# A change to a kernel

A Trainium2 kernel in raw Bass. Each change is traced through the code before it is run; then its result is given, and at the end why.

## The inputs

The reference program's inputs, by name, type and shape:

~~~text
x: float32 [16, 256, 256]
ctx_1024: float32 [16, 256, 256]
L0_attn_ln_w: float32 [256]
L0_attn_ln_b: float32 [256]
L0_attn_w_q: float32 [256, 256]
L0_attn_w_kv: float32 [256, 512]
L0_attn_w_o: float32 [256, 256]
L0_attn_theta: float32 []
L0_xattn_mlp_weight: float32 [1, 512]
L0_xattn_mlp_bias: float32 [1]
L0_ffn_gate_w: float32 [16, 256]
L0_ffn_w_gate: float32 [16, 256, 128]
L0_ffn_w_up: float32 [16, 256, 128]
L0_ffn_w_down: float32 [16, 128, 256]
L0_ffn_ws_gate: float32 [256, 128]
L0_ffn_ws_up: float32 [256, 128]
L0_ffn_ws_down: float32 [128, 256]
~~~

## The kernel

This version passes the check below. Parts that the changes do not touch are left out, as marked.

~~~python
from contextlib import ExitStack
import numpy as np
import concourse.bass as bass
from concourse import mybir
F32 = mybir.dt.float32
F32R = mybir.dt.float32r
F16 = mybir.dt.float16
BF16 = mybir.dt.bfloat16
I32 = mybir.dt.int32
U32 = mybir.dt.uint32
ALU = mybir.AluOpType
ACT = mybir.ActivationFunctionType
AX = mybir.AxisListType
P = 128
NB, T, D = 16, 256, 256
TT = T // P
KD = D // P
HEADS, HD = 16, 16
GROUPS = 4
HPG = HEADS // GROUPS
E, M, TOPK = 16, 128, 2
NTOK = NB * T
# ... lines 23 to 27 left out
SLOTS = (NTOK * TOPK) // P + E
NULLS = SLOTS - (NTOK * TOPK) // P
# ... lines 30 to 32 left out
EARLY = 16
assert EARLY * P <= PLANNED * T * TOPK - E * (P - 1)
SKIP_ROW = 1 << 20
WE = KD * 2 * M + D
# ... lines 37 to 49 left out
def build(nc, x, ctx_in, ln_w, ln_b, w_q, w_kv, w_o, theta, mlp_w, mlp_b,
          gate_wT, w_gate, w_up, w_down, ws_gate, ws_up, ws_down, out):
    with ExitStack() as ctx:
        def sb(name, shape, dt=F32):
            return ctx.enter_context(nc.sbuf_tensor(name, shape, dt))
        def under(name, shape, dt=F32):
            with nc.sbuf_tensor(name, shape, dt) as t:
# ... lines 57 to 62 left out
        with nc.sbuf_tensor("acc_start", [P, fronts], F32):
            with nc.sbuf_tensor("wqk_hi", [P, KD, 2 * D], F32R) as wqk_hi:
                with nc.sbuf_tensor("wv_hi", [P, KD, D], F32R) as wv_hi:
# ... lines 66 to 69 left out
        wv_w_lo = under("wv_w_lo", [P, KD, D], F32R)
# ... lines 71 to 73 left out
        wsgu_lo = under("wsgu_lo", [P, KD, 2 * M], F32R)
        wsgu = sb("wsgu", [P, KD, 2 * M])
        wo_hi = sb("wo_hi", [P, KD, D], F32R)
        wsgu_hi = sb("wsgu_hi", [P, KD, 2 * M], F32R)
# ... lines 78 to 82 left out
        wex = sb("wex", [P, E * WE])
# ... lines 84 to 89 left out
        identf = sb("identf", [P, P])
# ... lines 91 to 93 left out
        onesf = sb("onesf", [P, E])
# ... lines 95 to 120 left out
        xn = sb("xn", [P, TT, D])
        hT_hi = sb("hT_hi", [P, KD, T], F32R)
        hT_lo = sb("hT_lo", [P, KD, T], F32R)
# ... lines 124 to 132 left out
        vpair = sb("vpair", [P, HEADS, 32])
        vsum = sb("vsum", [P, GROUPS])
        oT = sb("oT", [P, GROUPS, T])
# ... lines 136 to 170 left out
        before = sb("before", [P, E])
# ... lines 172 to 179 left out
        XRING, YRING = 8, 4
        sq_flat = sq[:, :, :, :, :].rearrange("p a b c d -> p (a b c d)")
        vaug_flat = vaug[:, :, :, :, :].rearrange("p a b c d -> p (a b c d)")
        at = XRING * ROW
        xs = sq_flat[:, 0:at].rearrange("p (r w) -> p r w", r=XRING)
        exT = sq_flat[:, at:at + 2 * D].rearrange("p (r k t) -> p r k t", r=2, k=KD)
        at += 2 * D
        esg = sq_flat[:, at:at + 2 * M].rearrange("p (r m) -> p r m", r=2)
        at += 2 * M
        ehd = sq_flat[:, at:at + 2 * M].rearrange("p (r m) -> p r m", r=2)
        at += 2 * M
        ehT = sq_flat[:, at:at + 2 * P].rearrange("p (r m) -> p r m", r=2)
# ... lines 192 to 196 left out
        bank = [ctx.enter_context(nc.psum_tensor(f"bank{i}", [P, 512], F32)) for i in range(8)]
        PVB, FB, B6, B7 = 4, 5, 6, 7
# ... lines 199 to 216 left out
        xn_ok = sem("xn_ok")
        tx_ps = sem("tx_ps")
# ... lines 219 to 224 left out
        wlo_ok = sem("wlo_ok")
        qk_ps = sem("qk_ps")
        ro_ok = sem("ro_ok")
# ... lines 228 to 230 left out
        v_ps = sem("v_ps")
        v_ok = sem("v_ok")
        tqk_ps = sem("tqk_ps")
        qkT_ok = sem("qkT_ok")
        vp_ok = sem("vp_ok")
        c_ps = sem("c_ps")
        c_ok = sem("c_ok")
# ... lines 238 to 274 left out
        xs_in = [sem(f"xs_in{r}") for r in range(XRING)]
        etx_ps = sem("etx_ps")
        exT_ok = sem("exT_ok")
        gu_ps = sem("gu_ps")
        esg_ok = sem("esg_ok")
        ehd_ok = sem("ehd_ok")
        etd_ps = sem("etd_ps")
        ehT_ok = sem("ehT_ok")
        edn_ps = sem("edn_ps")
        ys_ok = sem("ys_ok")
# ... lines 285 to 291 left out
        def wait(eng, s, value):
            if not (isinstance(value, int) and value <= 0):
                eng.wait_ge(s, value)
        def wait_first(eng, s, value):
            wait(eng, s, value)
            if not isinstance(value, int):
                eng.sem_inc(passed[eng.engine], 1)
        def num(b):
            return b[0] * 2 + b[1]
# ... lines 301 to 311 left out
        def early(step, lo, hi):
            for n in range(lo, hi):
                step(n, n % XRING, None)
        def late(eng, step):
            with eng.Fori(EARLY // XRING, SLOTS // XRING) as m:
                for c in range(XRING):
                    step(m * XRING + c, c, m)
            for n in range(SLOTS, SLOTS + 3):
                step(n, n - SLOTS, None)
        def last_attended(b):
            return b is not None and isinstance(b[0], int) and b == LAST
        def read_plan(eng, at, count, top):
            return nc.values_load_multi_w_load_instructions(
                plan_i[0:1, bass.ds(at, count)], engines=[eng.engine], min_val=0, max_val=top,
                skip_runtime_bounds_check_because="the plan clamps the expert, and an expert's tiles end within its rows")[1]
        xv = x.rearrange("b (t p) d -> b p t d", p=P)
        cv = ctx_in.rearrange("b (t p) d -> b p t d", p=P)
        def first(b):
            return b is not None and isinstance(b[0], int) and b == (0, 0)
        @block.sync
        def _(sp):
            def load_x(j, b):
                wait(sp, xn_ok, j - 1)
                sp.dma_start(xa[:, b[1], :, :], xv[bass.ds(j, 1), :, :, :].rearrange("o p t d -> p (o t) d")).then_inc(xa_in[b[1]], 16)
            def load_back(j, b):
                wait(sp, h3_ok, j - 1)
                sp.dma_start(xb[:, b[1], :, :], xv[bass.ds(j, 1), :, :, :].rearrange("o p t d -> p (o t) d")).then_inc(xb_in[b[1]], 16)
                sp.dma_start(cx[:, b[1], :, :], cv[bass.ds(j, 1), :, :, :].rearrange("o p t d -> p (o t) d")).then_inc(cx_in[b[1]], 16)
# ... lines 340 to 348 left out
            sp.dma_start(wsgu[:, :, 0:M], ws_gate.rearrange("(k p) m -> p k m", p=P)).then_inc(ws_in, 16)
            sp.dma_start(wsgu[:, :, M:2 * M], ws_up.rearrange("(k p) m -> p k m", p=P)).then_inc(ws_in, 16)
# ... lines 351 to 361 left out
            def load_slot(n, c, m):
                if isinstance(n, int) and n >= SLOTS:
                    return
                if c == 0:
                    first_rows[:] = read_plan(sp, n, XRING, XROWS - P)
                q = n // YRING if isinstance(n, int) else m * 2 + c // YRING
                wait(sp, ys_out[c % YRING], (q - 1) * 16)
                sp.dma_start(xs[:, c, :], disp[bass.ds(first_rows[c], P), :]).then_inc(xs_in[c], 16)
# ... lines 370 to 372 left out
            sp.wait_ge(pv_ps, GROUPS * NB)
            early(load_slot, 0, EARLY)
# ... lines 375 to 380 left out
            for r in range(YRING):
                sp.wait_ge(ys_out[r], 16 * SLOTS // YRING)
# ... lines 383 to 385 left out
            with sp.Fori(0, NTILES // CRING - 1) as m:
                for r in range(CRING):
                    sp.wait_ge(fin_ok, m * CRING + r + 1)
                    sp.dma_start(ypair[:, r, :], yv[bass.ds((m * CRING + r + CRING) * P, P), :]).then_inc(yp_in[r], 16)
            sp.wait_ge(out_done, 16 * NTILES)
        @block.gpsimd
        def _(pool):
            pool.memset(identf[:, :], 0.0).then_inc(c_pool, 1)
# ... lines 394 to 396 left out
            pool.affine_select(out=identf[:, :], in_=identf[:, :], compare_op=ALU.not_equal, fill=1.0,
# ... lines 398 to 414 left out
            def rotate(j, t):
                pool.wait_ge(ro_ok, 2 * j + t + 1)
                wait(pool, stk_ok, 6 * j + 3 * t - 5)
                pool.tensor_tensor(rot[:, t, :], rt1[:, :], rt2[:, :], ALU.add).then_inc(rot_ok, 1)
            pool.wait_ge(c_dve, 1)
            def scatter(j, p):
# ... lines 421 to 427 left out
                for t in range(TT):
                    for k in range(TOPK):
                        i = t * TOPK + k
                        pool.indirect_dma_start(
                            disp, bass.IndirectOffsetOnAxis(ap=posi[:, p, i:i + 1].bitcast(U32), axis=0),
                            rows[k][:, p, t, :], None).then_inc(sent[p], 16)
            def step(att, back, front, nxt):
                if front:
                    rotate(num(front), 0)
                if back:
                    power(1, num(back), 1.0, EPS)
                if front:
                    rotate(num(front), 1)
                if back:
                    power(2, num(back), 1.0, EPS)
                if front:
                    j, p = num(front), front[1]
                    pool.wait_ge(v_ok, j + 1)
                    wait(pool, c_ps, j)
                    pool.tensor_tensor(vpair[:, :, 0:HD], vaug[:, p, 0, :, 0:HD], vaug[:, p, 1, :, 0:HD], ALU.add).then_inc(vp_ok, 1)
                if nxt:
                    power(0, num(nxt), 1.0 + EPS, EPS * EPS)
                if back:
                    j, p = num(back), back[1]
                    scatter(j, p)
            def send(n, c, m):
                if isinstance(n, int) and n < 3:
                    return
                wait_first(pool, ys_ok, n - 2)
                r, y = (c - 3) % XRING, (c - 3) % YRING
                pool.indirect_dma_start(
                    yexp, bass.IndirectOffsetOnAxis(ap=xs[:, r, D:D + 1].bitcast(U32), axis=0),
# ... lines 460 to 475 left out
            for i in range(FDMAS):
                pool.indirect_dma_start(
                    words, bass.IndirectOffsetOnAxis(ap=frow[:, i:i + 1].bitcast(U32), axis=0),
                    fzero[:, :, :].rearrange("p r w -> p (r w)"), None).then_inc(fill_in, 16)
            early(send, 10, EARLY)
            late(pool, send)
        @block.scalar
        def _(act):
# ... lines 484 to 497 left out
            high(wv_in, 16, wv_hi, wv_w)
            def load_experts():
                we = wex[:, :].rearrange("p (e n) -> p e n", e=E)
                for k in range(KD):
                    at = k * 2 * M
                    act.dma_start(we[:, :, at:at + M], w_gate[:, k * P:(k + 1) * P, :].rearrange("e p m -> p e m")).then_inc(wE_in, 16)
                    act.dma_start(we[:, :, at + M:at + 2 * M], w_up[:, k * P:(k + 1) * P, :].rearrange("e p m -> p e m")).then_inc(wE_in, 16)
                act.dma_start(we[:, :, KD * 2 * M:WE], w_down.rearrange("e p n -> p e n")).then_inc(wE_in, 16)
# ... lines 506 to 509 left out
            def squares(j, a):
                act.wait_ge(s_ps, 8 * j + a + 1)
                g = a // 2
                wait(act, pv_ps, GROUPS * j + g - 1)
# ... lines 514 to 518 left out
            def attended(j, b, h):
                act.wait_ge(pv_ps, GROUPS * j + 2 * h + 2)
                if h == 0:
                    act.wait_ge(c_ok, j + 1)
                    wait(act, to_ps, TT * j)
# ... lines 524 to 527 left out
            def high_part(j, t):
                act.wait_ge(rot_ok, 2 * j + t + 1)
                wait(act, tqk_ps, 4 * j + 2 * t - 2)
                act.activation(stack[:, t, :, 0, :], rot[:, t, :].rearrange("p (h d) -> p h d", d=HD),
                               ACT.Copy).then_inc(hi_ok, 1)
            def keep_wvT(jb):
                act.wait_ge(tw_ps, jb + 1)
                wait(act, wo_ps, jb)
                act.activation(wvT_hi[:, :, :].rearrange("p k (t c) -> p t k c", t=TT),
                               bank[B6][:, :].rearrange("p (t k c) -> p t k c", t=TT, k=KD), ACT.Copy).then_inc(wvTh_ok, 1)
            def keep_h3T(jb):
                act.wait_ge(th_ps, jb + 1)
                wait(act, sh_ps, jb)
                act.activation(h3T_hi[:, :, :].rearrange("p k (t c) -> p t k c", t=TT),
                               bank[B7][:, :].rearrange("p (t k c) -> p t k c", t=TT, k=KD), ACT.Copy).then_inc(h3Th_ok, 1)
            def sigmoids(jb):
                act.wait_ge(ga_ps, jb + 1)
                wait(act, ra_ok, 15 * jb)
                act.activation(score[:, :, :].rearrange("p t e -> p (t e)"), bank[B6][:, 0:TT * E], ACT.Sigmoid).then_inc(sco_ok, 1)
                act.wait_ge(sh_ps, jb + 1)
                wait(act, hid_ok, 2 * jb)
                act.activation(sgT[:, :], bank[B7][:, 0:T], ACT.Sigmoid).then_inc(sg_ok, 1)
            def step(att, back, front, nxt):
                ja = num(att) if att else None
                if att:
                    squares(ja, 0)
                if front:
                    jf = num(front)
                    act.wait_ge(tx_ps, jf + 1)
                    wait(act, v_ps, jf)
                    act.activation(hT_hi[:, :, :].rearrange("p k (t c) -> p t k c", t=TT),
                                   bank[FB][:, :].rearrange("p (t k c) -> p t k c", t=TT, k=KD), ACT.Copy).then_inc(hTh_ok, 1)
                if first(att):
# ... lines 561 to 564 left out
                if back:
                    jb = num(back)
                    keep_wvT(jb)
                if att:
                    squares(ja, 1)
                if front:
                    high_part(jf, 0)
                if att:
                    squares(ja, 2)
                    squares(ja, 3)
                if front:
                    high_part(jf, 1)
                    act.wait_ge(v_ps, jf + 1)
                    wait(act, pv_ps, GROUPS * (jf - 1))
                    act.activation(vaug[:, front[1], :, :, 0:HD].rearrange("p t h d -> p (t h) d"),
                                   bank[FB][:, :].rearrange("p (a d) -> p a d", d=HD), ACT.Copy).then_inc(v_ok, 1)
                if att:
                    squares(ja, 4)
                    squares(ja, 5)
                    attended(ja, att, 0)
                    squares(ja, 6)
                if back:
                    keep_h3T(jb)
                if att:
                    squares(ja, 7)
                if back:
                    sigmoids(jb)
                if att:
                    attended(ja, att, 1)
            def expert(n, c, m):
                small = isinstance(n, int)
                if not small or n < SLOTS:
                    act.wait_ge(etx_ps, n + 1)
                    if not small or n >= 2:
                        act.wait_ge(gu_ps, n - 1)
                    act.activation(exT[:, c % 2, :, :].rearrange("p k t -> p (k t)"), bank[c % 2][:, 0:D], ACT.Copy).then_inc(exT_ok, 1)
                if not small or 1 <= n <= SLOTS:
                    r = (c - 1) % 2
                    act.wait_ge(gu_ps, n)
                    if not small or n >= 3:
                        act.wait_ge(ehd_ok, n - 2)
                    act.activation(esg[:, r, :], bank[2 + r][:, 0:M], ACT.Silu).then_inc(esg_ok, 1)
            pipeline(act, step)
            keep_wvT(NB - 1)
            act.wait_ge(pv_ps, GROUPS * NB)
            early(expert, 0, 6)
            keep_h3T(NB - 1)
            early(expert, 6, 7)
            sigmoids(NB - 1)
            early(expert, 7, EARLY)
            late(act, expert)
            with act.Fori(0, NTILES) as m:
                act.wait_ge(fin_ok, m + 1)
                act.dma_start(out.rearrange("b t d -> (b t) d")[bass.ds(m * P, P), :],
                              acc[:, bass.ds(m * D, D)]).then_inc(out_done, 16)
        @block.vector
        def _(dve):
# ... lines 622 to 625 left out
            dve.memset(onesf[:, :], 1.0)
            dve.memset(vaug[:, :, :, :, HD + 1:32].rearrange("p a t h d -> p (a t h) d"), 0.0)
            dve.memset(vaug[:, :, :, :, HD:HD + 1].rearrange("p a t h d -> p (a t h) d"), 1.0)
            dve.memset(vpair[:, :, HD + 1:32], 0.0)
            dve.memset(vpair[:, :, HD:HD + 1], float(TT))
# ... lines 631 to 680 left out
            def low(count, lo, src, hi):
                dve.wait_ge(whi_ok, count)
                dve.tensor_tensor(lo[:, :, :], src[:, :, :], hi[:, :, :].bitcast(F32), ALU.subtract).then_inc(wlo_ok, 1)
            def low_rows(j, ok, free, done, lo, hi, b):
                dve.wait_ge(ok, j + 1)
                wait(dve, free, j)
# ... lines 687 to 691 left out
            def low_hT(j):
                low_rows(j, hTh_ok, v_ps, hT_ok, hT_lo, hT_hi, FB)
# ... lines 694 to 703 left out
            def rope(j, t):
                dve.wait_ge(qk_ps, 2 * j + t + 1)
                if t == 0 and isinstance(j, int) and j == 0:
                    dve.wait_ge(c_act, 4)
                wait(dve, rot_ok, 2 * j + t)
                src = bank[FB][:, :].rearrange("p (h d c) -> p h d c", d=HD // 2, c=2)
                swapped = bass.AP(src.tensor, src.offset + 1, [list(src.ap[0]), [HD, 2 * HEADS], [2, HD // 2], [-1, 2]])
# ... lines 711 to 713 left out
                dve.tensor_tensor(dst[1], swapped, sinr[:, t, :, :].unsqueeze(1).to_broadcast(shape), ALU.mult).then_inc(ro_ok, 1)
            def low_part(j, t):
                dve.wait_ge(hi_ok, 2 * j + t + 1)
                wait(dve, tqk_ps, 4 * j + 2 * t - 2)
# ... lines 718 to 722 left out
                back_to_front = bass.AP(kk.tensor, kk.offset + 3 * HD, [list(kk.ap[0]), [4 * HD, HEADS], [-2 * HD, 2], [1, HD]])
                dve.tensor_copy(back_to_front, kk[:, :, 0:4:2, :]).then_inc(stk_ok, 1)
            def keep_T(j, b, t, which):
                dve.wait_ge(tqk_ps, 4 * j + 2 * t + which + 1)
                if t == 0:
                    wait(dve, s_ps, 8 * (j - 1))
                dst = (qT, kT)[which]
                dve.tensor_copy(dst[:, b[1], :, t * P:(t + 1) * P],
                                bank[FB][:, :].bitcast(F16).rearrange("p (a c) -> p a c", c=P)).then_inc(qkT_ok, 1)
# ... lines 732 to 736 left out
            def plan_slots(b, start):
# ... lines 738 to 749 left out
                then(dve.tensor_tensor_scan(cum[:, :], onesf[:, :], ntl[:, :], float(start), ALU.mult, ALU.add))
                then(dve.tensor_scalar(le[:, :], cum[:, :], sidx[:, 0:1], None, ALU.is_le))
                if start:
                    early(expert, 10, 11)
# ... lines 754 to 763 left out
                dve.tensor_scalar(plan[:, 5:6], plan[:, 0:1], float(E - 1), float(WE), ALU.min, ALU.mult).then_inc(pcol_ok, 1)
                then(dve.tensor_scalar(plan[:, 3:4], plan[:, 0:1], float(EROWS), None, ALU.mult))
                dve.scalar_tensor_tensor(plan[:, 4:5], plan[:, 2:3], float(P), plan[:, 3:4], ALU.mult, ALU.add).then_inc(pcol_ok, 1)
                if not start:
                    then(dve.tensor_tensor(before[:, :], cum[:, :], ntl[:, :], ALU.subtract))
                    then(dve.tensor_scalar(before[:, :], before[:, :], float(EARLY), None, ALU.min))
                    then(dve.tensor_scalar(taken[:, :], cum[:, :], float(EARLY), None, ALU.min))
# ... lines 771 to 776 left out
            def divide(jb, pb):
                for t in range(TT):
# ... lines 779 to 782 left out
                    wait(dve, tw_ps, jb)
                    dve.tensor_tensor(wv[:, t, :].rearrange("p (h d) -> p h d", d=HD), o[:, :, 0:HD],
                                      rec[:, t, :].unsqueeze(2).to_broadcast([P, HEADS, HD]), ALU.mult).then_inc(wv_ok, 1)
            def project_context(jb, pb):
                if isinstance(jb, int) and jb == 0:
                    dve.wait_ge(ws_in, 16 * WLOADS)
                dve.wait_ge(cx_in[pb], halves[0] * 16 + 16)
                wait(dve, e_ps, jb)
# ... lines 791 to 817 left out
            def norm_three(jb, pb):
                dve.wait_ge(rr[2], 2 * jb + 2)
                wait(dve, sent[pb], halves[0] * (16 * TT * TOPK))
# ... lines 821 to 874 left out
            def keep_acc(jb, pb):
                dve.wait_ge(null_in, 16)
                dve.wait_ge(dn_ps, jb + 1)
                dve.tensor_tensor(acc[:, bass.ds(jb * (TT * D), TT * D)], bank[B7][:, :],
                                  x1[:, :, :].rearrange("p t d -> p (t d)"), ALU.add).then_inc(acc_ok, 1)
            def step(att, back, front, nxt):
                if back:
                    jb, pb = num(back), back[1]
                    halves[0] = back[0]
                    divide(jb, pb)
                if first(front):
                    low(1, wqk_lo, wqk, wqk_hi)
                    low(2, wv_w_lo, wv_w, wv_hi)
                if first(back):
# ... lines 889 to 891 left out
                if front:
                    low_hT(num(front))
                if back:
                    project_context(jb, pb)
                    low_wvT(jb)
                if last_attended(att):
                    plan_slots(FB, 0)
                if front:
                    jf, pf = num(front), front[1]
                    rope(jf, 0)
                if back:
                    residual_one(jb, pb)
                if last_attended(att):
                    keep_plan(FB, 0, EARLY)
                if front:
                    rope(jf, 1)
                if back:
                    residual_two(jb, pb)
                if front:
                    low_part(jf, 0)
                if back:
                    norm_three(jb, pb)
                if front:
                    keep_T(jf, front, 0, 0)
                    low_part(jf, 1)
                if back:
                    low_h3T(jb)
                if front:
                    keep_T(jf, front, 0, 1)
                if nxt:
                    jn, pn = num(nxt), nxt[1]
                    dve.wait_ge(xa_in[pn], nxt[0] * 16 + 16)
                    norm_stats(0, jn, xa[:, pn, :, :])
                if back:
                    top_experts(jb, pb)
                if nxt:
                    dve.wait_ge(rr[0], 2 * jn + 2)
                    wait(dve, tx_ps, jn)
                    if first(nxt):
                        dve.wait_ge(ln_in, 32)
                    for t in range(TT):
                        last = dve.scalar_tensor_tensor(xn[:, t, :], xa[:, pn, t, :], mv[:, 0, t, 0:1], lnw_r[:, :],
# ... lines 934 to 936 left out
                    for t in range(TT):
                        last = dve.scalar_tensor_tensor(xn[:, t, :], xn[:, t, :], rstd[:, 0, t:t + 1], lnb_r[:, :],
                                                        ALU.mult, ALU.add)
                    last.then_inc(xn_ok, 1)
                if front:
                    keep_T(jf, front, 1, 0)
                if back:
                    hidden(jb, pb)
                if front:
                    keep_T(jf, front, 1, 1)
                if back:
                    positions(jb, pb)
                    keep_acc(jb, pb)
                if front:
                    dve.wait_ge(c_ps, jf + 1)
                    wait(dve, o_ok, 2 * jf)
                    dve.tensor_copy(vsum[:, :], bank[FB][:, 0:GROUPS]).then_inc(c_ok, 1)
            def expert(n, c, m):
                small = isinstance(n, int)
                if not small or 1 <= n <= SLOTS:
                    r = (c - 1) % 2
                    dve.wait_ge(esg_ok, n)
                    if not small or n >= 3:
                        dve.wait_ge(etd_ps, n - 2)
                    dve.tensor_tensor(ehd[:, r, :], bank[2 + r][:, M:2 * M], esg[:, r, :], ALU.mult).then_inc(ehd_ok, 1)
                if not small or 2 <= n <= SLOTS + 1:
                    r = (c - 2) % 2
                    dve.wait_ge(etd_ps, n - 1)
                    if not small or n >= 4:
                        dve.wait_ge(edn_ps, n - 3)
                    dve.tensor_copy(ehT[:, r, :], bank[4 if small and n < EARLY else 4 + r][:, 0:P]).then_inc(ehT_ok, 1)
                if not small or n >= 3:
                    r, y = (c - 3) % XRING, (c - 3) % YRING
                    q = (n - 3) // YRING if small else m * 2 + (c - 3) // YRING
                    dve.wait_ge(edn_ps, n - 2)
                    wait(dve, ys_out[y], q * 16)
                    dve.tensor_scalar(ys[:, y, :], bank[5 if small and n < EARLY else 6 + r % 2][:, 0:D], xs[:, r, D + 1:D + 2], None, ALU.mult).then_inc(ys_ok, 1)
# ... lines 974 to 979 left out
            early(expert, 0, 2)
            residual_one(j, p)
            early(expert, 2, 4)
            residual_two(j, p)
            early(expert, 4, 6)
            norm_three(j, p)
            low_h3T(j)
            early(expert, 6, 7)
            top_experts(j, p)
            early(expert, 7, 8)
            hidden(j, p)
            positions(j, p)
            early(expert, 8, 9)
            keep_acc(j, p)
            early(expert, 9, 10)
            plan_slots(B6, EARLY)
            early(expert, 11, 12)
            keep_plan(B6, EARLY, P)
            early(expert, 12, EARLY)
            late(dve, expert)
            with dve.Fori(0, NTILES // CRING) as m:
                for r in range(CRING):
                    dve.wait_ge(yp_in[r], m * 16 + 16)
                    a = acc[:, bass.ds((m * CRING + r) * D, D)]
# ... lines 1004 to 1007 left out
        def _(pe):
            pe.wait_ge(c_pool, 6)
            pe.wait_ge(c_dve, 2)
            def product(dst, rows_hi, rows_lo, cols_hi, cols_lo, start, stop):
                pe.matmul(dst, rows_hi, cols_hi, start=start, stop=False)
                pe.matmul(dst, rows_hi, cols_lo, start=False, stop=False)
                return pe.matmul(dst, rows_lo, cols_hi, start=False, stop=stop)
            def scores(j, b, a):
                wait(pe, sq_ok, 8 * j + a - 1)
                if a == 0:
                    pe.wait_ge(qkT_ok, 4 * j + 4)
                for h in range(2):
                    for kt in range(TT):
                        lo = 64 * h
                        last = pe.matmul(bank[2 * (a % 2) + h][:, kt * T:(kt + 1) * T],
                                         kT[lo:lo + 64, b[1], a, kt * P:(kt + 1) * P],
                                         qT[lo:lo + 64, b[1], a, :], start=True, stop=True)
                last.then_inc(s_ps, 1)
            def weighted(j, b, g):
                pe.wait_ge(sq_ok, 8 * j + 2 * g + 2)
                if g % 2 == 0:
                    wait(pe, o_ok, 2 * j + g // 2)
                for kt in range(TT):
                    for h in range(HPG):
                        head = HPG * g + h
                        last = pe.matmul(bank[PVB][32 * h:32 * h + 32, (g % 2) * T:(g % 2 + 1) * T],
                                         vaug[:, b[1], kt, head, :], sq[:, (head // 2) % 4, head % 2, kt, :],
                                         start=(kt == 0), stop=(kt == TT - 1))
                last.then_inc(pv_ps, 1)
            def project_qk(j, t):
                if t == 0:
                    if isinstance(j, int) and j == 0:
                        pe.wait_ge(wlo_ok, 1)
                    pe.wait_ge(hT_ok, j + 1)
                else:
                    pe.wait_ge(ro_ok, 2 * j + 1)
                for k in range(KD):
                    tok = slice(t * P, (t + 1) * P)
                    last = product(bank[FB][:, :], hT_hi[:, k, tok], hT_lo[:, k, tok], wqk_hi[:, k, :], wqk_lo[:, k, :],
                                   k == 0, k == KD - 1)
                last.then_inc(qk_ps, 1)
            def transpose_qk(j, t, which):
                if which == 0:
                    pe.wait_ge(stk_ok, 6 * j + 3 * t + 3)
                if t == 0 and which == 0:
                    pe.wait_ge(v_ok, j + 1)
                else:
                    pe.wait_ge(qkT_ok, 4 * j + 2 * t + which)
                dst = bank[FB][:, :].bitcast(F16)
                for a in range(HEADS // 2):
                    h = which * HEADS + 2 * a
                    last = pe.transpose(dst[:, a * P:(a + 1) * P],
                                        stack[:, t, h:h + 2, :, :].rearrange("p h s d -> p (h s d)"), identh[:, :])
                last.then_inc(tqk_ps, 1)
            def transpose_out(jb, pb):
                for t in range(TT):
                    pe.wait_ge(o_ok, 2 * jb + 2)
                    if t == 0:
                        wait(pe, rb_ok, 6 * jb)
                    else:
                        wait(pe, acc_ok, jb)
                    for g in range(GROUPS):
                        last = pe.transpose(bank[(B6, B7)[t]][:, g * P:(g + 1) * P], oT[:, g, t * P:(t + 1) * P], identf[:, :])
                    last.then_inc(to_ps, 1)
            def transpose_wv(jb, pb):
                pe.wait_ge(wv_ok, TT * jb + TT)
                for t in range(TT):
                    for k in range(KD):
                        last = pe.transpose(bank[B6][:, (t * KD + k) * P:(t * KD + k + 1) * P], wv[:, t, k * P:(k + 1) * P], identf[:, :])
                last.then_inc(tw_ps, 1)
            def project_out(jb, pb):
                if isinstance(jb, int) and jb == 0:
                    pe.wait_ge(wlo_ok, 5)
                    pe.wait_ge(ws_in, 16 * WLOADS)
                pe.wait_ge(wvT_ok, jb + 1)
                for t in range(TT):
                    for k in range(KD):
                        tok = slice(t * P, (t + 1) * P)
                        last = product(bank[B7][:, t * D:(t + 1) * D], wvT_hi[:, k, tok], wvT_lo[:, k, tok], wo_hi[:, k, :],
                                       wo_lo[:, k, :], k == 0, k == KD - 1)
                last.then_inc(wo_ps, 1)
            def spread_context(jb, pb):
                pe.wait_ge(enc_ok, 2 * jb + 2)
                for t in range(TT):
                    last = pe.matmul(bank[B6][:, t * P:(t + 1) * P], enc[:, t:t + 1].to_broadcast([P, P]), identf[:, :],
                                     start=True, stop=True)
                last.then_inc(e_ps, 1)
            def transpose_rows(jb, pb):
                pe.wait_ge(h3_ok, jb + 1)
                for t in range(TT):
                    for k in range(KD):
# ... lines 1099 to 1105 stand in the diff
                        tok = slice(t * P, (t + 1) * P)
# ... lines 1107 to 1112 stand in the diff
                        last = product(bank[B7][:, s * T:(s + 1) * T], wsgu_hi[:, k, col], wsgu_lo[:, k, col],
                                       h3T_hi[:, k, :], h3T_lo[:, k, :], k == 0, k == KD - 1)
                last.then_inc(sh_ps, 1)
            def rank(jb, pb):
                pe.wait_ge(ra_ok, 15 * jb + 10)
                pe.wait_ge(sco_ok, jb + 1)
                for t in range(TT):
                    dst = bank[B6][:, t * E:(t + 1) * E]
                    pe.matmul(dst, tri[:, :], chosen[:, t, :], start=True, stop=False)
                    for s in range(t):
                        pe.matmul(dst, onesb[:, :], chosen[:, s, :], start=False, stop=False)
                    last = pe.matmul(dst, onesb[:, :], seen[:, :], start=False, stop=True)
                last.then_inc(rk_ps, 1)
            def shared_down(jb, pb):
                pe.wait_ge(hid_ok, 2 * jb + 2)
                for t in range(TT):
                    last = pe.matmul(bank[B7][:, t * D:(t + 1) * D], hidT[:, t * P:(t + 1) * P], wsd[:, :], start=True, stop=True)
                last.then_inc(dn_ps, 1)
            def count_tokens(b, batches):
                pe.wait_ge(rb_ok, 6 * batches)
                pe.matmul(bank[b][:, 0:E], onesb[:, :], seen[:, :], start=True, stop=True).then_inc(cnt_ps, 1)
            def transpose_plan(b, value):
                pe.wait_ge(pcol_ok, value)
# ... lines 1136 to 1164 stand in the diff
                    project_out(jb, pb)
                    spread_context(jb, pb)
                if last_attended(att):
                    transpose_plan(FB, 2)
                if front:
# ... lines 1170 to 1191 stand in the diff
                if att:
                    scores(ja, att, 6)
                if back:
                    transpose_rows(jb, pb)
                if front:
# ... lines 1197 to 1263 stand in the diff
            transpose_wv(j, p)
            pe.wait_ge(sq_ok, 8 * NB)
            pe.wait_ge(plan_ok, 2)
            pe.wait_ge(wE_in, 16 * 5)
            early(expert, 0, 2)
            project_out(j, p)
            spread_context(j, p)
# ... lines 1271 to 1277 stand in the diff
            shared_down(j, p)
            early(expert, 9, 10)
            count_tokens(B6, NB)
            early(expert, 10, 12)
            transpose_plan(B6, 4)
            early(expert, 12, EARLY)
            pe.wait_ge(plan_ok, 4)
            pe.wait_ge(acc_ok, NB)
            pe.wait_ge(ehT_ok, EARLY - 2)
            pe.wait_ge(ys_ok, EARLY - 3)
            late(pe, expert)
_INS = ["x", "ctx_1024", "L0_attn_ln_w", "L0_attn_ln_b", "L0_attn_w_q", "L0_attn_w_kv", "L0_attn_w_o", "L0_attn_theta",
        "L0_xattn_mlp_weight", "L0_xattn_mlp_bias", "L0_ffn_gate_w", "L0_ffn_w_gate", "L0_ffn_w_up", "L0_ffn_w_down",
        "L0_ffn_ws_gate", "L0_ffn_ws_up", "L0_ffn_ws_down"]
def kernel(**inputs):
    import concourse.bacc as bacc
    from concourse.bass_utils import run_bass_kernel_spmd
    nc = bacc.Bacc("TRN2", target_bir_lowering=False, num_devices=1)
    arrays, args = {}, []
    for name in _INS:
        a = np.ascontiguousarray(inputs[name])
        if name == "L0_attn_theta":
            a = a.reshape(1)
        if name == "L0_ffn_gate_w":
            a = np.ascontiguousarray(a.T)
        arrays[f"in_{name}"] = a
        args.append(nc.dram_tensor(f"in_{name}", a.shape, mybir.dt.from_np(a.dtype), kind="ExternalInput").ap())
    args.append(nc.dram_tensor("out_0", (NB, T, D), F32, kind="ExternalOutput").ap())
    build(nc, *args)
    r = run_bass_kernel_spmd(nc, [arrays], core_ids=[0])
    return r.results[0]["out_0"]
~~~

## The check

Each version is built for the chip and then run in the instruction-level simulator with its race detector on. The run must end, and the outputs must be finite and agree with the reference within bounds. A version can fail by a data race, a semaphore race, a deadlock, NaN or inf, wrong values, a read of memory that it has not written, or a refusal by the build. The simulator fills memory that was never written with NaN and refuses most reads of bytes that still belong to an earlier tile.

## Change 1, to the kernel above

~~~diff
--- before.py
+++ after.py
@@ -1099,7 +1099,7 @@
                         last = pe.transpose(bank[B7][:, (t * KD + k) * P:(t * KD + k + 1) * P],
                                             rows[0][:, pb, t, k * P:(k + 1) * P], identf[:, :])
                 last.then_inc(th_ps, 1)
-            def gate_and_shared(jb, pb):
+            def gate(jb, pb):
                 pe.wait_ge(h3T_ok, jb + 1)
                 for t in range(TT):
                     for k in range(KD):
@@ -1107,6 +1107,7 @@
                         last = product(bank[B6][:, t * E:(t + 1) * E], h3T_hi[:, k, tok], h3T_lo[:, k, tok], gwT_hi[:, k, :],
                                        gwT_lo[:, k, :], k == 0, k == KD - 1)
                 last.then_inc(ga_ps, 1)
+            def shared_in(jb, pb):
                 for s in range(2):
                     for k in range(KD):
                         col = slice(s * M, (s + 1) * M)
@@ -1136,29 +1137,89 @@
                 for i in range(2):
                     last = pe.matmul(bank[b][0:1, i * P:(i + 1) * P], plan[:, 4 + i:5 + i], identf[:, :], start=True, stop=True)
                 last.then_inc(plan_ps, 1)
+            def project_v(jf):
+                if isinstance(jf, int) and jf == 0:
+                    pe.wait_ge(wlo_ok, 2)
+                pe.wait_ge(ro_ok, 2 * jf + 2)
+                for t in range(TT):
+                    for k in range(KD):
+                        tok = slice(t * P, (t + 1) * P)
+                        last = product(bank[FB][:, t * D:(t + 1) * D], hT_hi[:, k, tok], hT_lo[:, k, tok], wv_hi[:, k, :],
+                                       wv_w_lo[:, k, :], k == 0, k == KD - 1)
+                last.then_inc(v_ps, 1)
+            def transpose_xn(jf):
+                pe.wait_ge(xn_ok, jf + 1)
+                wait(pe, c_ok, jf)
+                for t in range(TT):
+                    for k in range(KD):
+                        last = pe.transpose(bank[FB][:, (t * KD + k) * P:(t * KD + k + 1) * P], xn[:, t, k * P:(k + 1) * P], identf[:, :])
+                last.then_inc(tx_ps, 1)
+            def sum_v(jf):
+                pe.wait_ge(qkT_ok, 4 * jf + 4)
+                pe.wait_ge(vp_ok, jf + 1)
+                for g in range(GROUPS):
+                    last = pe.matmul(bank[FB][:, g:g + 1],
+                                     vpair[:, HPG * g:HPG * g + HPG, :].rearrange("p h d -> p (h d)"),
+                                     onesf[:, 0:1], start=True, stop=True)
+                last.then_inc(c_ps, 1)
+        columns = []
+        def expert(n, c, m):
+            small = isinstance(n, int)
+            if c == 0:
+                columns[:] = read_plan(pe, n + P, 4 + XRING if not small or n < SLOTS else 4, (E - 1) * WE)
+            if not small or n < SLOTS:
+                q = n // XRING + 1 if small else m + 1
+                pe.wait_ge(xs_in[c], q * 16)
+                if not small or n >= 2:
+                    pe.wait_ge(exT_ok, n - 1)
+                for k in range(KD):
+                    last = pe.transpose(bank[c % 2][:, k * P:(k + 1) * P], xs[:, c, k * P:(k + 1) * P], identf[:, :])
+                last.then_inc(etx_ps, 1)
+            if not small or 1 <= n <= SLOTS:
+                r = (c - 1) % 2
+                w = columns[c + 3]
+                pe.wait_ge(exT_ok, n)
+                if not small or n >= 3:
+                    pe.wait_ge(ehd_ok, n - 2)
+                for k in range(KD):
+                    last = pe.matmul(bank[2 + r][:, 0:2 * M], exT[:, r, k, :], wex[:, bass.ds(w + k * 2 * M, 2 * M)],
+                                     start=(k == 0), stop=(k == KD - 1))
+                last.then_inc(gu_ps, 1)
+            if not small or 2 <= n <= SLOTS + 1:
+                r = (c - 2) % 2
+                pe.wait_ge(ehd_ok, n - 1)
+                if small and 3 <= n < EARLY:
+                    pe.wait_ge(ehT_ok, n - 2)
+                elif not small or n >= EARLY:
+                    pe.wait_ge(ehT_ok, n - 3)
+                pe.transpose(bank[4 if small and n < EARLY else 4 + r][:, 0:P], ehd[:, r, :], identf[:, :]).then_inc(etd_ps, 1)
+            if not small or n >= 3:
+                r = (c - 3) % 2
+                w = columns[c + 1]
+                pe.wait_ge(ehT_ok, n - 2)
+                if small and 4 <= n < EARLY:
+                    pe.wait_ge(ys_ok, n - 3)
+                elif not small or n >= EARLY:
+                    pe.wait_ge(ys_ok, n - 4)
+                pe.matmul(bank[5 if small and n < EARLY else 6 + r][:, 0:D], ehT[:, r, :], wex[:, bass.ds(w + KD * 2 * M, D)], start=True, stop=True).then_inc(edn_ps, 1)
             def step(att, back, front, nxt):
                 ja = num(att) if att else None
+                jb, pb = (num(back), back[1]) if back else (None, None)
+                jf = num(front) if front else None
                 if att:
                     scores(ja, att, 0)
                     scores(ja, att, 1)
                 if back:
-                    jb, pb = num(back), back[1]
                     transpose_out(jb, pb)
                 if last_attended(att):
                     pe.wait_ge(c_ok, NB)
                     count_tokens(FB, PLANNED)
                 if front:
-                    jf, pf = num(front), front[1]
-                    pe.wait_ge(xn_ok, jf + 1)
-                    wait(pe, c_ok, jf)
-                    for t in range(TT):
-                        for k in range(KD):
-                            last = pe.transpose(bank[FB][:, (t * KD + k) * P:(t * KD + k + 1) * P], xn[:, t, k * P:(k + 1) * P], identf[:, :])
-                    last.then_inc(tx_ps, 1)
-                if back:
-                    transpose_wv(jb, pb)
+                    transpose_xn(jf)
                 if att:
                     scores(ja, att, 2)
+                if back:
+                    transpose_wv(jb, pb)
                 if front:
                     project_qk(jf, 0)
                 if back:
@@ -1170,22 +1231,12 @@
                     project_qk(jf, 1)
                 if att:
                     scores(ja, att, 3)
+                    weighted(ja, att, 0)
+                    scores(ja, att, 4)
+                if front:
+                    project_v(jf)
                 if att:
-                    weighted(ja, att, 0)
-                if front:
-                    if first(front):
-                        pe.wait_ge(wlo_ok, 2)
-                    pe.wait_ge(ro_ok, 2 * jf + 2)
-                    for t in range(TT):
-                        for k in range(KD):
-                            tok = slice(t * P, (t + 1) * P)
-                            last = product(bank[FB][:, t * D:(t + 1) * D], hT_hi[:, k, tok], hT_lo[:, k, tok], wv_hi[:, k, :],
-                                           wv_w_lo[:, k, :], k == 0, k == KD - 1)
-                    last.then_inc(v_ps, 1)
-                if att:
-                    scores(ja, att, 4)
                     scores(ja, att, 5)
-                if att:
                     weighted(ja, att, 1)
                 if front:
                     transpose_qk(jf, 0, 0)
@@ -1197,67 +1248,22 @@
                     transpose_qk(jf, 0, 1)
                 if att:
                     scores(ja, att, 7)
-                if back:
-                    gate_and_shared(jb, pb)
-                if att:
                     weighted(ja, att, 2)
-                if front:
-                    transpose_qk(jf, 1, 0)
+                if back:
+                    gate(jb, pb)
                 if att:
                     weighted(ja, att, 3)
                 if front:
+                    transpose_qk(jf, 1, 0)
+                if back:
+                    shared_in(jb, pb)
+                if front:
                     transpose_qk(jf, 1, 1)
                 if back:
                     rank(jb, pb)
                     shared_down(jb, pb)
                 if front:
-                    pe.wait_ge(qkT_ok, 4 * jf + 4)
-                    pe.wait_ge(vp_ok, jf + 1)
-                    for g in range(GROUPS):
-                        last = pe.matmul(bank[FB][:, g:g + 1],
-                                         vpair[:, HPG * g:HPG * g + HPG, :].rearrange("p h d -> p (h d)"),
-                                         onesf[:, 0:1], start=True, stop=True)
-                    last.then_inc(c_ps, 1)
-            columns = []
-            def expert(n, c, m):
-                small = isinstance(n, int)
-                if c == 0:
-                    columns[:] = read_plan(pe, n + P, 4 + XRING if not small or n < SLOTS else 4, (E - 1) * WE)
-                if not small or n < SLOTS:
-                    q = n // XRING + 1 if small else m + 1
-                    pe.wait_ge(xs_in[c], q * 16)
-                    if not small or n >= 2:
-                        pe.wait_ge(exT_ok, n - 1)
-                    for k in range(KD):
-                        last = pe.transpose(bank[c % 2][:, k * P:(k + 1) * P], xs[:, c, k * P:(k + 1) * P], identf[:, :])
-                    last.then_inc(etx_ps, 1)
-                if not small or 1 <= n <= SLOTS:
-                    r = (c - 1) % 2
-                    w = columns[c + 3]
-                    pe.wait_ge(exT_ok, n)
-                    if not small or n >= 3:
-                        pe.wait_ge(ehd_ok, n - 2)
-                    for k in range(KD):
-                        last = pe.matmul(bank[2 + r][:, 0:2 * M], exT[:, r, k, :], wex[:, bass.ds(w + k * 2 * M, 2 * M)],
-                                         start=(k == 0), stop=(k == KD - 1))
-                    last.then_inc(gu_ps, 1)
-                if not small or 2 <= n <= SLOTS + 1:
-                    r = (c - 2) % 2
-                    pe.wait_ge(ehd_ok, n - 1)
-                    if small and 3 <= n < EARLY:
-                        pe.wait_ge(ehT_ok, n - 2)
-                    elif not small or n >= EARLY:
-                        pe.wait_ge(ehT_ok, n - 3)
-                    pe.transpose(bank[4 if small and n < EARLY else 4 + r][:, 0:P], ehd[:, r, :], identf[:, :]).then_inc(etd_ps, 1)
-                if not small or n >= 3:
-                    r = (c - 3) % 2
-                    w = columns[c + 1]
-                    pe.wait_ge(ehT_ok, n - 2)
-                    if small and 4 <= n < EARLY:
-                        pe.wait_ge(ys_ok, n - 3)
-                    elif not small or n >= EARLY:
-                        pe.wait_ge(ys_ok, n - 4)
-                    pe.matmul(bank[5 if small and n < EARLY else 6 + r][:, 0:D], ehT[:, r, :], wex[:, bass.ds(w + KD * 2 * M, D)], start=True, stop=True).then_inc(edn_ps, 1)
+                    sum_v(jf)
             pipeline(pe, step)
             j, p = NB - 1, 1
             transpose_out(j, p)
@@ -1271,7 +1277,8 @@
             early(expert, 2, 6)
             transpose_rows(j, p)
             early(expert, 6, 7)
-            gate_and_shared(j, p)
+            gate(j, p)
+            shared_in(j, p)
             early(expert, 7, 8)
             rank(j, p)
             early(expert, 8, 9)
~~~

### Trace

1. The hunks, in order.
   - `gate_and_shared` is renamed `gate`. It keeps the wait on `h3T_ok`, the writes to `bank[B6]` and `ga_ps`.
   - A new `def shared_in` line splits off the `bank[B7]` products, which end in `sh_ps`.
   - New helpers `project_v` (`wlo_ok`, `ro_ok`, `bank[FB]`, `v_ps`), `transpose_xn` (`xn_ok`, `c_ok`, `bank[FB]`, `tx_ps`) and `sum_v` (`qkT_ok`, `vp_ok`, `bank[FB]`, `c_ps`).
   - `columns = []` and `expert` move from below `step` to above it.
   - In `step`, `jb`, `pb` and `jf` are computed at the top. `scores(ja, att, 2)` moves before `transpose_wv`, and `scores(ja, att, 4)` now precedes the v projection.
   - `gate` now follows `weighted(ja, att, 2)`. `weighted(ja, att, 3)` precedes `transpose_qk(jf, 1, 0)`, and `shared_in` follows that transpose.
   - The old inline blocks and the old `columns`/`expert` are removed.
   - The tail calls `gate(j, p)` and then `shared_in(j, p)`.

2. The split of `gate_and_shared`. The old body waited once, `pe.wait_ge(h3T_ok, jb + 1)`, then wrote B6 and then B7. `shared_in` has no wait of its own. Could it read `h3T_hi` or `h3T_lo` early? Both call sites have `gate(jb, pb)` earlier on the same queue, and a wait there holds everything queued behind it. For jb = 0 that wait is on 1, for jb = 7 on 8, for jb = 15 on 16, and `shared_in` is behind it each time. The suspicion closes on that line.

3. `project_v` replaces `if first(front): pe.wait_ge(wlo_ok, 2)` with `if isinstance(jf, int) and jf == 0`. For front (0, 0), `num` gives 0, an integer, so the wait is emitted in the same trip. Its other wait is `pe.wait_ge(ro_ok, 2 * jf + 2)`: 2 for jf = 0 and 32 for jf = 15, the same as the removed block. `transpose_xn` keeps `xn_ok` and `c_ok`. `sum_v` keeps `qkT_ok` at 4 * jf + 4 and `vp_ok` at jf + 1. No wait is lost in these texts.

4. The placement of `columns` and `expert`. The removed lines read `-            columns = []` and `-            def expert(n, c, m):`, at twelve columns of indentation, inside `def _(pe):`, which itself stands at eight. The added lines read `+        columns = []` and `+        def expert(n, c, m):`, at eight columns. Their body (`small = isinstance(n, int)`) stands at twelve. Is that a difference of scope or only of layout? In Python a statement at eight columns ends the suite of `def _(pe):`, whose body is at twelve. `columns` and `expert` therefore become statements of the `with ExitStack() as ctx:` suite of `build`.

5. What then owns the lines after `expert`? The last added line of its body, under `if not small or n >= 3:`, is the `edn_ps` matmul at sixteen columns. The next line is `            def step(att, back, front, nxt):` at twelve columns. That is the body indentation of the new `expert`, so `step` is a nested function of `expert`. The same holds for `            pipeline(pe, step)`, `j, p = NB - 1, 1`, `transpose_out(j, p)`, the `early(expert, ...)` calls and `late(pe, expert)`. All are at twelve columns and form the end of the body of `expert`. `_INS` at column zero then ends `build`.

6. Does this stop Python from compiling or running the file? The indentation is consistent: eight for the statement, twelve for the body, and each later line fits a level that is open. `pe`, `transpose_out` and `scores` are free names inside `expert` and would be looked up only if `expert` ran. The scalar and vector functions define their own local `expert`, so their `early(expert, ...)` calls use those. The only uses of the tensor `expert` are inside its own body. No printed line calls it, so no NameError arises.

7. What does the tensor queue then hold? The body of `_(pe)` is `pe.wait_ge(c_pool, 6)`, `pe.wait_ge(c_dve, 2)` and a series of `def` statements from `product` to `sum_v`. None of those helpers is called there, since every call stood in `step`, in the tail or inside another helper. The queue holds two waits and no matmul or transpose. The increments of `tx_ps`, `qk_ps`, `v_ps`, `tqk_ps`, `s_ps`, `pv_ps`, `gu_ps`, `edn_ps` and the rest of the tensor semaphores are never emitted.

8. Who waits for them? First trip: vector writes `xn` and increments `xn_ok`; `transpose_xn(0)` should answer with `tx_ps`, but it is not on any queue. Scalar's step for front (0, 0) reaches `act.wait_ge(tx_ps, jf + 1)`, that is 1, against a semaphore that stays 0. So `hTh_ok` stays 0. Vector's `low_hT(0)` goes through `low_rows`, whose `dve.wait_ge(ok, j + 1)` is `hTh_ok` at 1, and it stops too. `ro_ok` is never raised, so pool stops at `pool.wait_ge(ro_ok, 2 * j + t + 1)`.

9. Sync reaches at the latest `sp.wait_ge(pv_ps, GROUPS * NB)`, that is 4 * 16 = 64, with `pv_ps` at 0. Middle and last trips are not reached. The Trainium skill's page on debugging hangs gives an unsatisfiable set of semaphore waits as a usual cause of a hang. This is that case, on every schedule.

10. Could another failure come before it? Reads of PSUM by scalar and vector stand behind the tensor semaphores: the first is `bank[FB]` behind `tx_ps`. No bank that was never written is therefore read first. Fewer tensor accesses add no new pair of unordered accesses, and the surviving queues keep their own waits. The set-up lines partly left out do not depend on the move.

11. The reordered `step`, had it run: `weighted(ja, att, 3)` waits for `sq_ok` at 8 * j + 8. Scalar issues `squares(ja, 7)` before `sigmoids(jb)`, whose `sh_ps` wait needs the later `shared_in`. `transpose_qk(jf, 1, 0)` needs `qkT_ok` at 4 * j + 2, raised by `keep_T(jf, front, 0, 1)`, which vector issues before `hidden`. No cycle shows in those printed lines, but the order never reaches a queue.

12. Weighing. One fault is certain: the eight-column `columns = []` closes the tensor function, and the whole tensor program falls into an uncalled function. Scalar's wait on `tx_ps` at 1 is the first met, and vector, pool and sync follow. The forecast is a hang, with the run never ending and no output compared.

Verdict before the run: it deadlocks (chance of passing: 3 in 100).

### Result

The version deadlocked.

~~~text
DeadlockException: Deadlock detected!
simulate(): machine quiescent with 18 timeline(s) still parked — deadlock:
  core 0 I-1688: parked on SemWait { wait: SyncWait { sync_type: semaphore, id: 128, ant_name: Some("hTh_ok"), wait_mode: sem_ge_imm, wait_value: Some(1), wait_reg: None }, receive_overhead_ns: 7 }
  core 0 I-3188: parked on SemWait { wait: SyncWait { sync_type: semaphore, id: 97, ant_name: Some("barrier_Pool_Activation_PE_DVE_SP_release"), wait_mode: sem_ge_imm, wait_value: Some(1), wait_reg: None }, receive_overhead_ns: 12 }
  core 0 I-430: parked on SemWait { wait: SyncWait { sync_type: semaphore, id: 135, ant_name: Some("ro_ok"), wait_mode: sem_ge_imm, wait_value: Some(1), wait_reg: None }, receive_overhead_ns: 35 }
  core 0 I-71: parked on SemWait { wait: SyncWait { sync_type: semaphore, id: 125, ant_name: Some("xn_ok"), wait_mode: sem_ge_imm, wait_value: Some(2), wait_reg: None }, receive_overhead_ns: 0 }
  core 0 I-917: parked on SemWait { wait: SyncWait { sync_type: semaphore, id: 126, ant_name: Some("tx_ps"), wait_mode: sem_ge_imm, wait_value: Some(1), wait_reg: None }, receive_overhead_ns: 8 }
[cut]
~~~

## Trying a fix

Steps 4 to 8 found it: `columns = []` at eight columns closes `_(pe)`. The message's `tx_ps` and `hTh_ok` at 1, `ro_ok` at 1 and `xn_ok` at 2 all lack an answer to `transpose_xn`. The repair re-indents `columns` and `expert`, returning `step` and `pipeline` to the tensor function.

~~~diff
--- before.py
+++ after.py
@@ -1163,44 +1163,44 @@
                                      onesf[:, 0:1], start=True, stop=True)
                 last.then_inc(c_ps, 1)
-        columns = []
-        def expert(n, c, m):
-            small = isinstance(n, int)
-            if c == 0:
-                columns[:] = read_plan(pe, n + P, 4 + XRING if not small or n < SLOTS else 4, (E - 1) * WE)
-            if not small or n < SLOTS:
-                q = n // XRING + 1 if small else m + 1
-                pe.wait_ge(xs_in[c], q * 16)
-                if not small or n >= 2:
-                    pe.wait_ge(exT_ok, n - 1)
-                for k in range(KD):
-                    last = pe.transpose(bank[c % 2][:, k * P:(k + 1) * P], xs[:, c, k * P:(k + 1) * P], identf[:, :])
-                last.then_inc(etx_ps, 1)
-            if not small or 1 <= n <= SLOTS:
-                r = (c - 1) % 2
-                w = columns[c + 3]
-                pe.wait_ge(exT_ok, n)
+            columns = []
+            def expert(n, c, m):
+                small = isinstance(n, int)
+                if c == 0:
+                    columns[:] = read_plan(pe, n + P, 4 + XRING if not small or n < SLOTS else 4, (E - 1) * WE)
+                if not small or n < SLOTS:
+                    q = n // XRING + 1 if small else m + 1
+                    pe.wait_ge(xs_in[c], q * 16)
+                    if not small or n >= 2:
+                        pe.wait_ge(exT_ok, n - 1)
+                    for k in range(KD):
+                        last = pe.transpose(bank[c % 2][:, k * P:(k + 1) * P], xs[:, c, k * P:(k + 1) * P], identf[:, :])
+                    last.then_inc(etx_ps, 1)
+                if not small or 1 <= n <= SLOTS:
+                    r = (c - 1) % 2
+                    w = columns[c + 3]
+                    pe.wait_ge(exT_ok, n)
+                    if not small or n >= 3:
+                        pe.wait_ge(ehd_ok, n - 2)
+                    for k in range(KD):
+                        last = pe.matmul(bank[2 + r][:, 0:2 * M], exT[:, r, k, :], wex[:, bass.ds(w + k * 2 * M, 2 * M)],
+                                         start=(k == 0), stop=(k == KD - 1))
+                    last.then_inc(gu_ps, 1)
+                if not small or 2 <= n <= SLOTS + 1:
+                    r = (c - 2) % 2
+                    pe.wait_ge(ehd_ok, n - 1)
+                    if small and 3 <= n < EARLY:
+                        pe.wait_ge(ehT_ok, n - 2)
+                    elif not small or n >= EARLY:
+                        pe.wait_ge(ehT_ok, n - 3)
+                    pe.transpose(bank[4 if small and n < EARLY else 4 + r][:, 0:P], ehd[:, r, :], identf[:, :]).then_inc(etd_ps, 1)
                 if not small or n >= 3:
-                    pe.wait_ge(ehd_ok, n - 2)
-                for k in range(KD):
-                    last = pe.matmul(bank[2 + r][:, 0:2 * M], exT[:, r, k, :], wex[:, bass.ds(w + k * 2 * M, 2 * M)],
-                                     start=(k == 0), stop=(k == KD - 1))
-                last.then_inc(gu_ps, 1)
-            if not small or 2 <= n <= SLOTS + 1:
-                r = (c - 2) % 2
-                pe.wait_ge(ehd_ok, n - 1)
-                if small and 3 <= n < EARLY:
+                    r = (c - 3) % 2
+                    w = columns[c + 1]
                     pe.wait_ge(ehT_ok, n - 2)
-                elif not small or n >= EARLY:
-                    pe.wait_ge(ehT_ok, n - 3)
-                pe.transpose(bank[4 if small and n < EARLY else 4 + r][:, 0:P], ehd[:, r, :], identf[:, :]).then_inc(etd_ps, 1)
-            if not small or n >= 3:
-                r = (c - 3) % 2
-                w = columns[c + 1]
-                pe.wait_ge(ehT_ok, n - 2)
-                if small and 4 <= n < EARLY:
-                    pe.wait_ge(ys_ok, n - 3)
-                elif not small or n >= EARLY:
-                    pe.wait_ge(ys_ok, n - 4)
-                pe.matmul(bank[5 if small and n < EARLY else 6 + r][:, 0:D], ehT[:, r, :], wex[:, bass.ds(w + KD * 2 * M, D)], start=True, stop=True).then_inc(edn_ps, 1)
+                    if small and 4 <= n < EARLY:
+                        pe.wait_ge(ys_ok, n - 3)
+                    elif not small or n >= EARLY:
+                        pe.wait_ge(ys_ok, n - 4)
+                    pe.matmul(bank[5 if small and n < EARLY else 6 + r][:, 0:D], ehT[:, r, :], wex[:, bass.ds(w + KD * 2 * M, D)], start=True, stop=True).then_inc(edn_ps, 1)
             def step(att, back, front, nxt):
                 ja = num(att) if att else None
~~~

With `columns` and `expert` at twelve columns, `pipeline(pe, step)` and the tail run inside `_(pe)`, so `tx_ps` rises. The new risk is the reordered `step`, which has not yet run. `scores(ja, att, 4)` needs only `squares(ja, 2)`, which does not need `project_v`; `weighted(ja, att, 3)` needs `squares(ja, 7)`, ahead of `sigmoids`; and `gate` still precedes `shared_in`. The printed waits close no cycle, so a pass is likely, with the left-out lines as the remaining doubt. Chance of passing: 90 in 100.

The patched version passed the check.

One phrase of the try needs mending: the waits lack the answer of `transpose_xn`, not an answer to it. `tx_ps` is the increment it would make; `hTh_ok`, `ro_ok` and the second `xn_ok` stand behind it, and `ro_ok` needs `qk_ps` from `project_qk` as well. The run confirms that the re-indented block returns `step`, `pipeline` and the tail to `_(pe)`, and that the reordered `step` ends with right outputs in the simulator; the patched version was not run on a chip. The patch cures the fault, adds no wait and gives up no part of the change. The split of `gate` from `shared_in` and each moved call passed only together, so none of them is proven alone.

## Why change 1 failed

Python's block rule decides the case: a statement indented less than a function's body ends that function, and a helper that is defined but never called puts nothing on an engine's queue. Before the change, `columns` and `expert` stood at the body's twelve columns, so `step`, `pipeline` and the tail stayed beside them in `_(pe)`. A chip would hang as well, since the increments are in no instruction stream (not run).

The trace in hindsight. The forecast was right, and by the real cause. Steps 4, 5 and 7 decided it. Step 9 said only what sync reaches "at the latest"; the wait on `xn_ok` at 2 is an earlier stop, likely that of the loader in `load_x`, whose calls are left out. Step 7's count of two waits covers only the printed body of `_(pe)`: the message's wait on the barrier release is likely the tensor engine's, since the other four printed waits belong to the other four engines. Step 11's view that the reordered `step` shows no cycle is borne out in the simulator, because the patched version keeps that order. Steps 6 and 7 relied on no omitted line calling the moved `expert`; the result agrees.

To carry over. When a change moves statements or nested functions in a Python-built kernel, compare the indentation of the moved block with the enclosing body, and check that the lines after it still belong to the engine's function and are called.
